# A change to a kernel

A Trainium2 kernel in Tile. Each change is traced through the code before it is run; then its result is given, and at the end why.

## The inputs

From the reference program:

~~~python
kernel_name = 'mk_gnn_preln_d2_gnn_r16_5e939a'
~~~

The reference program's inputs, by name, type and shape:

~~~text
x: float32 [6250, 256]
src: int32 [106250]
dst: int32 [106250]
edge_type_8: int32 [106250]
L0_gnn_W_rel: float32 [3, 8, 256, 256]
L0_gnn_W_root: float32 [3, 256, 256]
L0_gnn_bias: float32 [3, 256]
L1_gnn_Wv: float32 [256, 256]
L1_gnn_bv: float32 [256]
L1_gnn_wq: float32 [256]
L1_gnn_bq: float32 []
L1_gnn_wk: float32 [256]
L1_gnn_bk: float32 []
~~~

## The kernel

This version passes the check below. Parts that the changes do not touch are left out, as marked.

~~~python
import math
from contextlib import ExitStack
import concourse.bass as bass
import concourse.tile as tile
from concourse import mybir
from concourse.bass import ds
from concourse.masks import make_identity
from concourse._compat import with_exitstack
F32 = mybir.dt.float32
BF16 = mybir.dt.bfloat16
I32 = mybir.dt.int32
AF = mybir.ActivationFunctionType
ALU = mybir.AluOpType
AX = mybir.AxisListType
PSUM = bass.MemoryType.PSUM
DRAM = bass.MemoryType.DRAM
P = 128
KS = 19
NO_NODE = 1 << 20
MASKED = -1.0e30
FLOOR = -1.0e29
EPS = 1e-5
# ... lines 23 to 28 stand in the diff
GP = 4
STEP = 135
LEAD = 4
WIDE = 191
BITS = 6
# ... lines 34 to 49 stand in the diff
    x: bass.AP,
    src: bass.AP,
    dst: bass.AP,
    edge_type: bass.AP,
    w_rel: bass.AP,
    w_root: bass.AP,
    bias: bass.AP,
    wv: bass.AP,
    bv: bass.AP,
    wq: bass.AP,
    bq: bass.AP,
    wk: bass.AP,
    bk: bass.AP,
    out: bass.AP,
    spare: bass.AP,
):
    nc = tc.nc
    N, D = x.shape
    E = src.shape[0]
    L, R = w_rel.shape[0], w_rel.shape[1]
    KH = D // P
    NT = -(-N // P)
    BP = -(-E // (P * KS))
    EP = BP * KS
    NB = P * BP
    HX = D + 1
    groups = [list(range(g, min(g + 4, NT))) for g in range(0, NT, 4)]
    def rows(t: int) -> int:
        return min(P, N - t * P)
    consts = ctx.enter_context(tc.tile_pool(name="consts", bufs=1))
    dram = ctx.enter_context(tc.tile_pool(name="dram", bufs=1, space=DRAM))
    accp = ctx.enter_context(tc.tile_pool(name="accp", bufs=1))
# ... lines 82 to 84 left out
    nc.gpsimd.iota(iota_n, pattern=[[1, P]], base=0, channel_multiplier=0,
# ... lines 86 to 88 left out
    etab = dram.tile([NB + P, 3 * KS], I32)
    xr = dram.tile([N, R * D], F32)
    hx = dram.tile([N, HX], F32)
    xr_rows = xr.rearrange("n (r e) -> (n r) e", e=D)
    first0 = consts.tile([1, NT], I32)
    first = consts.tile([1, NT], I32)
    span_i = consts.tile([1, 1], I32)
    with tc.tile_pool(name="prep", bufs=1) as prep, \
            tc.tile_pool(name="prep_ps", bufs=1, space=PSUM) as prep_ps:
        def load_edges(name: str, a: bass.AP, fill: int):
            s = prep.tile([P, EP], I32, name=name)
# ... lines 100 to 113 left out
        et = prep.tile([P, BP, 3, KS], I32)
        nc.vector.scalar_tensor_tensor(et[:, :, 0, :], src_s, float(R), typ_s,
                                       op0=ALU.mult, op1=ALU.add)
        nc.vector.tensor_copy(et[:, :, 1, :], src_s)
        nc.vector.tensor_copy(et[:, :, 2, :], dst_s)
        nc.sync.dma_start(etab[0:NB, :].rearrange("(p b) w -> p (b w)", b=BP),
                          et.rearrange("p b s k -> p (b s k)"))
        pad = prep.tile([P, 3 * KS], I32)
        nc.vector.memset(pad[:, :2 * KS], 0)
        nc.vector.memset(pad[:, 2 * KS:], NO_NODE)
        nc.sync.dma_start(etab[NB:NB + P, :], pad)
# ... lines 125 to 132 left out
        for t_, base, step, n, mult in ((begins, 0, P, NT, 0), (ends, P, P, NT, 0),
                                        (up, 1, 1, BP, BP), (down, NB, -1, BP, -BP)):
            nc.gpsimd.iota(t_, pattern=[[step, n]], base=base, channel_multiplier=mult,
                           allow_small_or_imprecise_dtypes=True)
        shape = [P, NT, BP]
# ... lines 138 to 165 left out
    def windows(body):
        nc.vector.tensor_copy(first, first0)
        with tc.For_i(0, span, P):
            with tc.tile_pool(name="ewp", bufs=4) as ewp:
                for t in range(NT):
                    at = nc.sync.value_load(first[0:1, t:t + 1], min_val=0, max_val=NB)
# ... lines 172 to 184 left out
    def load_x(pool, ts: list[int]):
        xt = pool.tile([P, 4, D], F32, name="xt")
# ... lines 187 to 216 left out
    with tc.tile_pool(name="weights", bufs=2) as wp:
# ... lines 218 to 227 left out
        def transform(pool, ps_pool, t: int, ht: bass.AP, weights):
            wr, wo, bb = weights
            xs = pool.tile([P, R * D], F32, name="xs")
            for g in range(R // 2):
# ... lines 232 to 235 left out
                to = xs[:, 2 * g * D:(2 * g + 2) * D]
# ... lines 237 to 246 left out
        with tc.tile_pool(name="tw", bufs=2) as tw, \
                tc.tile_pool(name="tps", bufs=2, space=PSUM) as tps:
            for ts in groups:
                xt = load_x(tw, ts)
# ... lines 251 to 253 left out
        for l in range(L):
            if l + 1 < L:
                weights = load_weights(l + 1)
            with tc.tile_pool(name="sw", bufs=2) as sw, \
                    tc.tile_pool(name="sps", bufs=2, space=PSUM) as sps:
                def add_messages(t: int, ew, local):
                    msg = sw.tile([P, KS, D], F32, name="msg", bufs=1)
                    for j in range(KS):
                        gather(msg[:, j, :], xr_rows, ew[:, j:j + 1])
                    hot = sw.tile(by_edge, F32, name="hot")
# ... lines 264 to 271 left out
            if l + 1 < L:
                with tc.tile_pool(name="tw", bufs=2) as tw, \
                        tc.tile_pool(name="tps", bufs=2, space=PSUM) as tps:
# ... lines 275 to 282 left out
    for to, of in ((bv_s, bv), (wq_s, wq), (wk_s, wk)):
# ... lines 284 to 286 left out
    for to, of in ((bq_s, bq), (bk_s, bk)):
# ... lines 288 to 295 left out
    with tc.tile_pool(name="hw", bufs=3) as hw, \
            tc.tile_pool(name="hps", bufs=2, space=PSUM) as hps:
        for ts in groups:
            xt = load_x(hw, ts)
# ... lines 300 to 319 left out
    with tc.tile_pool(name="aw", bufs=2) as aw, \
            tc.tile_pool(name="aps", bufs=2, space=PSUM) as aps:
        chunks = [list(range(g, min(g + 4, KS))) for g in range(0, KS, 4)]
        def attend(t: int, ew, local):
# ... lines 324 to 333 left out
            for js in chunks:
                pq = aps.tile([P, 4, P], F32, name="pq", bufs=3)
                for i, j in enumerate(js):
# ... lines 337 to 352 left out
            nc.vector.tensor_scalar(s, s, corr, part, op0=ALU.mult, op1=ALU.add)
            po = aps.tile([P, D], F32, name="po")
            for js in chunks:
                pe = aps.tile([P, 4, P], F32, name="pe", bufs=3)
                for i, j in enumerate(js):
                    nc.tensor.transpose(pe[:, i, :], c[:, j * P:(j + 1) * P], ident)
                ex = aw.tile([P, 4, P], F32, name="ex", bufs=3)
                if js[0] % 8:
                    nc.scalar.copy(ex[:, :len(js), :], pe[:, :len(js), :])
                else:
                    nc.vector.tensor_copy(ex[:, :len(js), :], pe[:, :len(js), :])
                for i, j in enumerate(js):
# ... lines 365 to 367 left out
            nc.vector.scalar_tensor_tensor(v, v, corr, po, op0=ALU.mult, op1=ALU.add)
# ... lines 369 to 371 left out
    for ts in groups:
        for t in ts:
            nc.vector.scalar_tensor_tensor(val[:, t, :], val[:, t, :], s_n[:, t:t + 1],
                                           acc[:, t, :], op0=ALU.mult, op1=ALU.add)
# ... lines 376 to 400 left out
):
    nc = tc.nc
    N, D = x.shape
    E = src.shape[0]
    L, R = w_rel.shape[0], w_rel.shape[1]
    KH = D // P
    HX = D + 1
    NT = -(-N // P)
    NG = E // GE
    REST = E - NG * GE
    KR = -(-math.ceil(REST * (1 - N / E) + 4) // P) if REST else 0
    NC = NG * GK + KR
    PB = GP * GK
    NB = -(-NC // PB)
    NW = -(-(NC - LAST) // CW) + 1
    NLONG = NC - LAST - (NW - 1) * (CW - 1)
    NS = NW - 1 - NLONG
# ... lines 418 to 427 stand in the diff
    keep = ctx.enter_context(tc.tile_pool(name="keep", bufs=1))
    dram = ctx.enter_context(tc.tile_pool(name="tables", bufs=1, space=DRAM))
    ident = keep.tile([P, P], F32)
    make_identity(nc, ident)
    up_s = keep.tile([P, WMAX], F32)
    nc.gpsimd.iota(up_s, pattern=[[1, WMAX]], base=0, channel_multiplier=0,
                   allow_small_or_imprecise_dtypes=True)
    eps = keep.tile([P, 1], F32)
    nc.vector.memset(eps, EPS)
    tab = [dram.tile([N + P, 3 * D], BF16, name=f"tab{i}") for i in range(L)]
    hx = dram.tile([N + P, HX], F32, name="hx")
    xa = dram.tile([N + P, D], F32, name="xa")
    src_t = keep.tile([P, NC], I32)
    seg = keep.tile([P, NC], F32)
    seg_p = keep.tile([P, NW], F32)
    loc = keep.tile([P, NC], F32)
    loc_p = keep.tile([P, NW], F32)
    own = keep.tile([P, NC], BF16)
# ... lines 446 to 451 stand in the diff
    def by_window(a: bass.AP):
        return [(slice(w, w + n), a[:, c:c + n * k].rearrange("p (t k) -> p t k", k=k), k)
                for w, n, c, k in runs]
    def in_front(a: bass.AP):
        for w, n, c, k in runs:
            i = 0 if w else 1
            yield (slice(w + i, w + n), a[:, c - 1 + i * k:c + (n - 1) * k:k])
    raw_k = [n // 2 for n in sizes]
    raws = ctx.enter_context(tc.tile_pool(name="raws", bufs=1)).tile([P, NW, 1, D], F32)
    first = ctx.enter_context(ExitStack())
    nw = first.enter_context(tc.tile_pool(name="nw", bufs=3))
    with tc.tile_pool(name="prep", bufs=1) as prep, \
            tc.tile_pool(name="prep_ps", bufs=1, space=PSUM) as prep_ps:
        WL = WIDE + 2
        LB = NG // GP
        def load_edges(name: str, a: bass.AP, front: int, fill: int, eng):
            s = prep.tile([PB, NB, WL], I32, name=name)
            nc.vector.memset(s[:, 0, :LEAD], front)
            nc.vector.memset(s[:, LB, :], fill)
            def load(to: bass.AP, g: int, i: int, dims):
                at = a.offset + g * GE + i * STEP - LEAD
                eng.dma_start(to, bass.AP(tensor=a.tensor, offset=at, ap=dims))
# ... lines 474 to 491 left out
        first_d = prep.tile([PB, NB], I32)
# ... lines 493 to 498 left out
        dst_r = load_edges("dst_r", dst, -1, N, nc.sync)
        typ_r = load_edges("typ_r", edge_type, 0, 0, nc.scalar)
        src_r = load_edges("src_r", src, -1, N, nc.scalar)
        col = prep.tile([PB, 8], F32)
        nc.gpsimd.iota(lane, pattern=[[0, 1]], base=0, channel_multiplier=1,
                       allow_small_or_imprecise_dtypes=True)
        place, t0 = col[:, 0:1], col[:, 1:2]
        nc.vector.tensor_copy(place, lane[:PB])
        for h in range(1, GP):
            nc.vector.tensor_scalar(t0, lane[:PB], h * GK - 0.5, -float(GK), op0=ALU.is_ge,
                                    op1=ALU.mult)
            nc.vector.tensor_add(place, place, t0)
        not_first = prep.tile([PB, 1], I32)
        nc.vector.tensor_scalar(not_first, place, 0.5, -1.0, op0=ALU.is_ge, op1=ALU.mult)
        not_last = prep.tile([PB, 1], I32)
# ... lines 514 to 517 left out
        nc.vector.tensor_scalar(off, place, float(STEP - P), float(-LEAD - OWN), op0=ALU.mult,
                                op1=ALU.add)
        low = prep.tile([PB, NB], I32)
        nc.vector.tensor_scalar(low, first_d, off, None, op0=ALU.add)
        dif = prep.tile([PB, NB, WIDE + 1], I32)
        nc.vector.tensor_tensor(dif, dst_r[:, :, 1:], dst_r[:, :, :WIDE + 1], ALU.subtract)
        ahead = prep.tile([PB, NB, WIDE], I32)
        nc.vector.tensor_tensor(ahead, dst_r[:, :, :WIDE],
                                low.unsqueeze(2).to_broadcast([PB, NB, WIDE]), ALU.subtract)
        tag = prep.tile([PB, NB, WIDE + 1], I32, name="tag")[:, :, :WIDE]
        nc.vector.scalar_tensor_tensor(tag, ahead, 8.0, typ_r[:, :, :WIDE], op0=ALU.mult,
                                       op1=ALU.add)
        nxt = prep.tile([PB, NB, WIDE], I32, name="nxt")
        nc.vector.scalar_tensor_tensor(nxt, typ_r[:, :, 1:WIDE + 1], 1.0, dif[:, :, 1:],
                                       op0=ALU.add, op1=ALU.mult)
        nc.vector.scalar_tensor_tensor(tag, nxt, 512.0, tag, op0=ALU.mult, op1=ALU.add)
# ... lines 534 to 536 left out
        some = prep.tile([PB, NB, WIDE], I32)
# ... lines 538 to 540 left out
        for part, m in ((slice(0, LEAD), not_first),
                        (slice(GE - (GK - 1) * STEP + LEAD, WIDE), not_last)):
            w_ = word[0][:, :, part]
            nc.vector.tensor_tensor(w_, w_, m.unsqueeze(2).to_broadcast(
                [PB, NB, part.stop - part.start]), ALU.bitwise_and)
        nc.vector.tensor_scalar(some[:, LB, :], dst_r[:, LB, :WIDE], float(N), -1.0,
# ... lines 547 to 549 left out
        with tc.tile_pool(name="moves", bufs=1, space=PSUM) as mps:
            n = WIDE
            for k in range(BITS):
                a, z = word[k % 2], word[(k + 1) % 2]
                m = mps.tile([PB, NB, WIDE + 1], I32, name="m")
# ... lines 555 to 564 left out
        for name, shift, mask in (("src", 14, (1 << 13) - 1), ("at", 0, (OWN + 63) * 8),
                                  ("rel", 0, 7), ("own", 9, 15)):
            i_ = prep.tile([PB, NB, P], I32, name="i_", bufs=2)
            nc.vector.tensor_scalar(i_, done, shift, mask, op0=ALU.logical_shift_right,
                                    op1=ALU.bitwise_and)
            f = prep.tile([PB, NB, P], F32, name=f"{name}_f")
            nc.scalar.copy(f, i_)
            parts_f[name] = f
        def turned(name: str):
            for b in range(0, NB, 4):
                pt = prep_ps.tile([P, 4 * PB], F32, name="turn", bufs=3)
                c0, c1 = b * PB, min((b + 4) * PB, NC)
                for i in range(b, min(b + 4, NB)):
                    n = min(PB, NC - i * PB)
                    nc.tensor.transpose(pt[:, (i - b) * PB:(i - b) * PB + n],
                                        parts_f[name][:n, i, :], ident[:n, :n])
                yield pt[:, :c1 - c0], slice(c0, c1)
        for pt, cs in turned("src"):
            nc.vector.tensor_scalar_min(src_t[:, cs], pt, float(N - 1))
        for t in range(NW):
# ... lines 585 to 588 left out
        low_f = prep.tile([PB, NB], F32)
        nc.vector.tensor_scalar_mul(low_f, low, float(R))
        diag = prep.tile([PB, NB, PB], F32)
        nc.vector.tensor_tensor(
            diag[:PB], ident[:PB, :PB].unsqueeze(1).to_broadcast([PB, NB, PB]),
            low_f[:PB].unsqueeze(2).to_broadcast([PB, NB, PB]), ALU.mult)
        ones = prep.tile([P, P], F32)
        nc.vector.memset(ones, 1.0)
        low_b = prep.tile([P, NC], F32, name="low_b")
        flat = diag.rearrange("p b c -> p (b c)")
        for c0 in range(0, NC, 4 * PB):
            c1 = min(c0 + 4 * PB, NC)
            pb = prep_ps.tile([P, 4 * PB], F32, name="turn", bufs=3)
            nc.tensor.matmul(pb[:, :c1 - c0], ones[:PB], flat[:PB, c0:c1], start=True, stop=True)
            nc.scalar.copy(low_b[:, c0:c1], pb[:, :c1 - c0])
        dst_t = prep.tile([P, NC], F32)
        seg_t = prep.tile([P, NC], F32)
        for pt, cs in turned("at"):
            nc.vector.tensor_tensor(dst_t[:, cs], pt, low_b[:, cs], ALU.add)
        for pt, cs in turned("rel"):
            nc.vector.tensor_tensor(seg_t[:, cs], pt, dst_t[:, cs], ALU.add)
        for pt, cs in turned("own"):
            nc.scalar.copy(own[:, cs], pt)
        front = prep.tile([1, NW], F32)
        nc.vector.memset(front[:, 0:1], -1.0)
        for at, view, k in by_window(dst_t):
            nc.vector.tensor_scalar_mul(base[:, at], view[0:1, :, 0], 1.0 / R)
# ... lines 616 to 626 stand in the diff
        wides = {}
        for n in ranges:
            lows[n] = prep.tile([P, n], F32, name=f"lows{n}")
            lows_n[n] = keep.tile([P, n], F32, name=f"lows_n{n}")
# ... lines 631 to 639 stand in the diff
            shape = [P, at.stop - at.start, n]
# ... lines 641 to 648 stand in the diff
                                    ALU.subtract)
        nc.vector.memset(loc_p[:, 0:1], -1.0)
        nc.vector.memset(seg_p[:, 0:1], -1.0)
        for at, view in in_front(dst_t):
# ... lines 653 to 663 stand in the diff
        def at_most(a: bass.AP, most: float):
            v = next(vs)
            v = viol[:a.shape[0], v:v + 1]
            nc.vector.tensor_reduce(v, a, AX.X if len(a.shape) == 2 else AX.XY, ALU.max)
            nc.vector.tensor_scalar_add(v, v, -(most + 0.5))
        def at_least(a: bass.AP, least: float):
            v = next(vs)
            v = viol[:a.shape[0], v:v + 1]
            nc.vector.tensor_reduce(v, a, AX.X if len(a.shape) == 2 else AX.XY, ALU.min)
            nc.vector.tensor_scalar(v, v, -1.0, least - 0.5, op0=ALU.mult, op1=ALU.add)
        def count_of():
            i = next(ns)
            return counts[:, i:i + 1]
        at_most(over, -1.0)
        scr = prep.tile([P, NC], F32, name="low_b")
        nc.vector.scalar_tensor_tensor(scr, seg, float(-4 * OWN), seg, op0=ALU.is_gt, op1=ALU.mult)
        at_least(scr, 0.0)
        wide = prep.tile([PB, NB, WIDE], F32, name="nxt")
        least = prep.tile([PB, NB, WIDE + 1], F32, name="tag")
        nc.scalar.activation(least, dif, AF.Relu, scale=-1.0, accum_out=count_of())
        nc.scalar.activation(least, dif, AF.Relu, bias=minus[:PB], accum_out=count_of())
# ... lines 685 to 687 left out
        nc.vector.scalar_tensor_tensor(wide, dif[:, :, :WIDE], 1.0, dif[:, :, 1:], op0=ALU.mult,
                                       op1=ALU.mult, accum_out=count_of())
        nc.vector.tensor_scalar_add(counts, counts, -0.5)
        for rows_, bs in ((PB, slice(0, LB)), (NG % GP * GK + KR, slice(LB, LB + 1))):
            at_least(ahead[:rows_, bs, 0], float(OWN))
            at_most(ahead[:rows_, bs, WIDE - 1], float(OWN + (1 << BITS) - 1))
        end = GE - 1 - (GK - 1) * STEP + LEAD
        for rows_, bs in ((PB, slice(0, LB)), (NG % GP * GK, slice(LB, LB + 1))):
            if rows_:
                t_ = prep.tile([PB, NB], F32, name="t_", bufs=2)
                nc.vector.tensor_scalar(t_[:rows_, bs], ahead[:rows_, bs, end], -1.0,
                                        float(OWN + end - (P - 1)), op0=ALU.mult, op1=ALU.add)
                nc.vector.tensor_scalar(t_[:rows_, bs], t_[:rows_, bs], is_last[:rows_], None,
                                        op0=ALU.mult)
# ... lines 702 to 707 stand in the diff
        row = prep.tile([1, NW], F32)
        nc.vector.tensor_sub(row[:, :NW - 1], base[:, 1:], base[:, :NW - 1])
        at_most(row[:, :NW - 1], float(P))
        at_most(base[:, 0:1], 0.0)
        at_most(base[:, NW - 2:NW - 1], float(N - P))
        at_most(base[:, NW - 1:NW], float(N - 1))
        at_least(base[:, NW - 1:NW], float(N - spans[LAST]))
        bad = prep.tile([P, 1], F32)
        nc.vector.tensor_reduce(bad, viol, AX.X, ALU.max)
        bad_ps = prep_ps.tile([P, P], F32)
        nc.tensor.transpose(bad_ps, bad.to_broadcast([P, P]), ident)
        bad_m = prep.tile([1, 1], F32)
        nc.vector.tensor_reduce(bad_m, bad_ps[0:1, :], AX.X, ALU.max)
        bad_f = prep.tile([1, 1], F32)
# ... lines 722 to 724 left out
        nc.vector.tensor_add(lane_w, lane, base_b[:, NW - 1:NW])
        nc.vector.tensor_copy(last_i, lane_w)
        nc.vector.tensor_scalar_min(lane_w, lane_w, float(N - 1))
        nc.vector.tensor_copy(last_c, lane_w)
    def moments(pool, xt: bass.AP, n: int, m: int = P):
        mv = pool.tile([P, 4, 2], F32, name="mv")
        for i in range(n):
            st = pool.tile([P, 6], F32, name="st")
            nc.vector.bn_stats(st[:m], xt[:m, i, :])
# ... lines 734 to 739 left out
    nc.scalar.dma_start(tab[0][N:N + P, :], zero)
    zero_f = nw.tile([P, HX], F32, bufs=1)
    nc.gpsimd.memset(zero_f, 0.0)
    nc.scalar.dma_start(hx[N:N + P, :], zero_f)
    for ts in groups:
        n = len(ts)
        xt = nw.tile([P, 4, D], F32, name="xt", bufs=6)
        whole = rows(ts[-1]) == P
        if whole:
            nc.sync.dma_start(
                xt[:, :n, :],
                x[ts[0] * P:(ts[-1] + 1) * P, :].rearrange("(t p) d -> p t d", p=P))
        else:
            nc.vector.memset(xt[:, n - 1, :], 0.0)
            for i, t in enumerate(ts):
                nc.sync.dma_start(xt[:rows(t), i, :], x[t * P:t * P + rows(t), :])
        mv, rstd = moments(nw, xt, n)
# ... lines 757 to 760 left out
        for i in range(n):
            nc.scalar.activation(xt[:, i, :], xt[:, i, :], AF.Relu, bias=shift[:, i:i + 1],
                                 scale=rstd[:, i:i + 1])
        hml = nw.tile([P, 4, 3, D], BF16, name="hml")
        nc.scalar.copy(hml[:, :n, 0, :], xt[:, :n, :])
        nc.vector.tensor_sub(xt[:, :n, :], xt[:, :n, :], hml[:, :n, 0, :])
        nc.scalar.copy(hml[:, :n, 1, :], xt[:, :n, :])
        nc.vector.tensor_sub(hml[:, :n, 2, :], xt[:, :n, :], hml[:, :n, 1, :])
# ... lines 769 to 772 left out
        else:
            for i, t in enumerate(ts):
# ... lines 775 to 777 left out
    def ordered_path():
        cst = path.enter_context(tc.tile_pool(name="cst", bufs=1))
        cps = path.enter_context(tc.tile_pool(name="cps", bufs=1, space=PSUM))
        up = cps.tile([P, WMAX], F32)
        nc.vector.tensor_copy(up, up_s)
        k_n = cst.tile([P, NW], F32)
        loops = cst.tile([P, NW, P], BF16)
        wv_s = cst.tile([P, KH, D], F32)
        bv_s = cst.tile([P, D], F32)
        bs = path.enter_context(tc.tile_pool(name="bs", bufs=3))
        def gather(to: bass.AP, table: bass.AP, index: bass.AP):
            nc.gpsimd.indirect_dma_start(
                out=to, out_offset=None, in_=table[:N, :],
                in_offset=bass.IndirectOffsetOnAxis(ap=index, axis=0))
        def at_base(t: int, after: bass.AP):
            first = bs.tile([1, 1], I32, name="first")
            nc.vector.scalar_tensor_tensor(first, after[0:1, 0:1], 0.0, base[:, t:t + 1],
                                           op0=ALU.mult, op1=ALU.add)
            return nc.sync.value_load(first[0:1, 0:1], min_val=0,
                                      max_val=N - P if t < NW - 1 else N - 1)
        with ExitStack() as s:
            s.enter_context(tc.manual_schedule())
# ... lines 800 to 810 stand in the diff
            STEPS = UPTO + 3
            heads = []
            for name in ("q", "k"):
                heads.append([one.tile([P, D], F32, name=f"w{name}"),
# ... lines 815 to 820 stand in the diff
            nc.vector.tensor_copy(ident_b, ident)
            def load_weights(l: int):
                wr = wp.tile([P, KH, R, D], F32, name="wr")
                for k in range(KH):
                    nc.scalar.dma_start(
                        wr[:, k], w_rel[l, :, k * P:(k + 1) * P, :].rearrange("r p e -> p r e"))
                wo = wp.tile([P, KH, D], F32, name="wo")
                nc.scalar.dma_start(wo, w_root[l].rearrange("(k p) e -> p k e", p=P))
                bb = wp.tile([P, D], F32, name="bb")
                nc.scalar.dma_start(bb, rows_bcast(bias[l], D))
                return wr, wo, bb
            def load_head():
                nc.scalar.dma_start(wv_s, wv.rearrange("(k p) e -> p k e", p=P))
                nc.scalar.dma_start(bv_s, rows_bcast(bv, D))
                for (w, b, _, _), w_of, b_of in zip(heads, (wq, wk), (bq, bk)):
                    nc.scalar.dma_start(w, rows_bcast(w_of, D))
                    nc.scalar.dma_start(b, rows_bcast(b_of, 1))
            def turn_heads():
                for w, b, u, c in heads:
                    scr = rp.tile([P, D], F32, name="scr")
                    col = rp.tile([P, KH], F32, name="col")
                    diag = rp.tile([P, KH, P], F32, name="x_t", bufs=2)
                    pt = ops.tile([P, KH, P], F32, name="pt")
                    for h in range(KH):
# ... lines 845 to 849 left out
                        nc.tensor.matmul(pt[:, h, :], ones_p, diag[:, h, :], start=(h == 0),
                                         stop=(h == KH - 1), skip_group_check=True)
                    nc.scalar.copy(u, pt.rearrange("p h f -> p (h f)"))
# ... lines 853 to 855 left out
            def norm_split(msg: bass.AP, xr: bass.AP):
                mv, std = moments(rp, xr, 1)
                yield
                nc.vector.reciprocal(std[:, :1], std[:, :1])
                rstd = std
                v = xr[:, 0, :]
                nc.vector.tensor_scalar(v, v, mv[:, 0, 0:1], rstd[:, 0:1], op0=ALU.subtract,
                                        op1=ALU.mult)
                nc.scalar.activation(msg[:, 0, :], v, AF.Relu)
                yield
                nc.vector.scalar_tensor_tensor(v, v, 0.0, msg[:, 0, :], op0=ALU.max,
                                               op1=ALU.subtract)
                nc.scalar.copy(msg[:, 1, :], v)
                yield
                nc.vector.tensor_sub(msg[:, 2, :], v, msg[:, 1, :])
                yield
# ... lines 872 to 887 stand in the diff
                    if k % 2:
# ... lines 889 to 898 stand in the diff
                        nc.tensor.matmul(pt[:, k, :m], xt[:m, i, k * P:(k + 1) * P],
# ... lines 900 to 918 stand in the diff
                last = l + 1 == L
                if last and x0 is None:
                    x0 = rp.tile([P, D], F32, name="x0")
                    nc.sync.dma_start(x0, x[ds(at, P), :])
                for _ in range(FROM):
                    yield
                parts = UPTO - FROM
                todo = [(r, h) for r in range(R) for h in range(KH)] + [(R, h) for h in range(KH)]
                po = ops.tile([P, D], F32, name="po")
                done = 0
                for i in range(parts):
                    upto = len(todo) * (i + 1) // parts
                    for r, h in todo[done:upto]:
                        if r < R:
                            nc.tensor.matmul(po[:m], ag[:, h, r, :m], wr[:, h, r, :],
                                             start=(r == 0 and h == 0), stop=False,
                                             skip_group_check=True)
                        else:
                            nc.tensor.matmul(po[:m], x_t[:, h, :m], wo[:, h, :], start=False,
                                             stop=(h == KH - 1), skip_group_check=True)
                    done = upto
                    yield
                v = rp.tile([P, D], F32, name="v")
                nc.vector.tensor_add(v[:m], po[:m], bb[:m])
                if not last:
                    hml = rp.tile([P, 3, D], BF16, name="hml")
                    nc.scalar.activation(hml[:m, 0, :], v[:m], AF.Relu)
                    yield
                    nc.vector.scalar_tensor_tensor(v[:m], v[:m], 0.0, hml[:m, 0, :], op0=ALU.max,
                                                   op1=ALU.subtract)
                    nc.scalar.copy(hml[:m, 1, :], v[:m])
                    yield
                    nc.vector.tensor_sub(hml[:m, 2, :], v[:m], hml[:m, 1, :])
                    nc.sync.dma_start(tab[l + 1][ds(at, m), :],
# ... lines 953 to 955 left out
                nc.vector.scalar_tensor_tensor(x1[:m, 0, :], v[:m], 0.0, x0[:m], op0=ALU.max,
                                               op1=ALU.add)
                mv, rstd = moments(rp, x1, 1, m)
                nc.sync.dma_start(xa[ds(at, m), :], x1[:m, 0, :])
                yield
# ... lines 961 to 967 left out
                yield
                scr = rp.tile([P, D], F32, name="scr")
                qk = rp.tile([P, 2], F32, name="qk")
                for c, (_, _, u, off) in enumerate(heads):
                    nc.vector.scalar_tensor_tensor(scr[:m], row[:m, :D], 1.0, u[:m], op0=ALU.mult,
                                                   op1=ALU.mult, accum_out=qk[:m, c:c + 1])
                    to = k_n[:m, t:t + 1] if c else row[:m, D:HX]
                    nc.vector.tensor_add(to, qk[:m, c:c + 1], off[:m])
                    if c == 0:
                        nc.sync.dma_start(hx[ds(at, m), :], row[:m])
            order = [(t, k) for t in range(NW) for k in range(sizes[t])]
            for _ in count_loops(0):
                pass
            for l in range(L):
# ... lines 982 to 984 left out
                hots: list[tuple[bass.AP, bass.AP | None]] = []
                def make_hots():
# ... lines 987 to 989 left out
                    hot_p = None
                    if k == 0 and t > 0:
                        hot_p = op.tile([P, R], BF16, name="hot_p", bufs=3)
                        nc.vector.tensor_scalar(hot_p, up[:, :R], seg_p[:, t:t + 1], None,
                                                op0=ALU.is_equal)
                    width = R * max(hi - lo for lo, hi in ranges[sizes[t]][k:k + n])
                    pair = op.tile([P, 2, WMAX], BF16, name="hots", bufs=5)
                    nc.vector.tensor_tensor(
                        pair[:, :n, :width], up[:, :width].unsqueeze(1).to_broadcast([P, n, width]),
                        seg[:, i:i + n].unsqueeze(2).to_broadcast([P, n, width]), ALU.is_equal)
                    for j in range(n):
                        hots.append((pair[:, j, :], hot_p if j == 0 else None))
                while len(hots) < AHEAD:
                    make_hots()
# ... lines 1004 to 1010 stand in the diff
                                            max_val=N - P if t < NW - 1 else N - 1)
                    m = spans[sizes[t]]
                    xt = rp.tile([P, 3, D], BF16, name="xt", bufs=2)
                    nc.sync.dma_start(xt[:m].rearrange("p s d -> p (s d)"),
                                      tab[l][ds(at, m), :])
                    own_of[t] = (at, xt)
                load_own(0)
                for i, (t, k) in enumerate(order):
# ... lines 1019 to 1055 stand in the diff
                        msg = mp.tile([P, 3, D], BF16, name="msg")
                        gather(msg.rearrange("p s d -> p (s d)"), tab[l], src_t[:, i:i + 1])
                    if len(hots) < min(i + AHEAD, len(order)):
# ... lines 1059 to 1074 stand in the diff
                            made = norm_split(raw_m, raws[:, t])
                        for _ in range(-(-4 // raw_k[t]) if k >= raw_k[t] - 4 else 0):
# ... lines 1077 to 1084 stand in the diff
                        for f in list(unfinished):
                            if next(f, "done") == "done":
                                unfinished.remove(f)
                    if l == L - 1 and i == CW // 2:
                        turn_heads()
                    if k == n - 1:
                        unfinished.append(finish(l, at, x_t, x0, ag, weights, t))
                for c in to_copy:
                    evacuate(*c)
                for f in unfinished:
                    for _ in f:
                        pass
        with ExitStack() as s:
            mp = s.enter_context(tc.tile_pool(name="heads", bufs=48))
            ep = s.enter_context(tc.tile_pool(name="edges", bufs=6))
            cp = s.enter_context(tc.tile_pool(name="logits", bufs=2))
            rp = s.enter_context(tc.tile_pool(name="rows2", bufs=2))
            aps = s.enter_context(tc.tile_pool(name="aps", bufs=1, space=PSUM))
            NE = CW + 2
            ahead = None
            for t in range(NW):
                n, m = sizes[t], spans[sizes[t]]
                refs = [] if ahead is None else [(ahead, loc_p[:, t:t + 1])]
                for k in range(n):
                    c = first_c[t] + k
                    msg = mp.tile([P, HX], F32, name="head")
                    gather(msg, hx, src_t[:, c:c + 1])
                    refs.append((msg, loc[:, c:c + 1]))
                ahead = refs[-1][0]
                mine = rp.tile([P, HX], F32, name="mine")
                refs.append((mine, lane))
                chunks = [list(range(g, min(g + 4, len(refs)))) for g in range(0, len(refs), 4)]
# ... lines 1117 to 1122 left out
                for g, js in enumerate(chunks):
                    pq = aps.tile([P, 4, P], F32, name="pq", bufs=3)
                    for i, j in enumerate(js):
# ... lines 1126 to 1128 left out
                        if j == 0:
                            at = at_base(t, other)
                            xt = rp.tile([P, D], F32, name="xt")
                            nc.sync.dma_start(xt[:m], xa[ds(at, m), :])
                            nc.vector.tensor_add(xt[:m], xt[:m], bv_s[:m])
                            nc.sync.dma_start(mine, hx[ds(at, P), :])
# ... lines 1135 to 1139 left out
                    to = c_t[:m, js[0] * P:(js[-1] + 1) * P]
                    nc.scalar.activation(to, flat, AF.Identity, scale=SLOPE, bias=k2)
                    nc.vector.tensor_reduce(tops[:m, g:g + 1], flat, AX.X, ALU.max)
                    nc.vector.scalar_tensor_tensor(to, flat, k1, to, op0=ALU.add, op1=ALU.max)
# ... lines 1144 to 1146 left out
                nc.vector.tensor_scalar(m2, top, SLOPE, k2, op0=ALU.mult, op1=ALU.add)
                nc.vector.scalar_tensor_tensor(neg, top, k1, m2, op0=ALU.add, op1=ALU.max)
# ... lines 1149 to 1152 left out
                for g, js in enumerate(chunks):
                    pe = aps.tile([P, 4, P], F32, name="pe", bufs=2)
                    for i, j in enumerate(js):
# ... lines 1156 to 1158 left out
                    if g % 2:
                        nc.scalar.copy(ex[:, :len(js), :m], pe[:, :len(js), :m])
                    else:
                        nc.vector.tensor_copy(ex[:, :len(js), :m], pe[:, :len(js), :m])
                    for i, j in enumerate(js):
# ... lines 1164 to 1195 left out
def kernel(**inputs):
# ... lines 1197 to 1203 left out
    for name in _INS:
# ... lines 1205 to 1208 left out
        args.append(nc.dram_tensor(f"in_{name}_dram", a.shape, _mybir.dt.from_np(a.dtype),
                                   kind="ExternalInput").ap())
    shape = inputs["x"].shape
# ... lines 1212 to 1216 left out
~~~

## The check

Each version is built for the chip and then run in the instruction-level simulator with its race detector on. The run must end, and the outputs must be finite and agree with the reference within bounds. A version can fail by a data race, a semaphore race, a deadlock, NaN or inf, wrong values, a read of memory that it has not written, or a refusal by the build. The simulator fills memory that was never written with NaN and refuses most reads of bytes that still belong to an earlier tile. Tile gives a tile its slot at its first write; tiles of one tag take their slots in the order in which the code first writes them, while other ready work may be reordered; a deadlock over slots is found when the kernel is built.

## Change 1, to the kernel above

~~~diff
--- before.py
+++ after.py
@@ -23,6 +23,7 @@
 SLOPE = 0.2
 CW = 14
 LAST = 5
+PART = 5
 SPREAD = 4.25
 GE = 4336
 GK = 32
@@ -34,16 +35,10 @@
 OWN = 1024
 def rows_bcast(src: bass.AP, n: int) -> bass.AP:
     return bass.AP(tensor=src.tensor, offset=src.offset, ap=[[0, P], [1, n]])
-def node_ranges(n: int, mean: float) -> list[tuple[int, int]]:
-    wander = math.sqrt(mean - 1.0) / mean**1.5
-    out = []
-    for k in range(n):
-        a, b = P * k, P * (k + 1)
-        lo = math.floor(a / mean - SPREAD * wander * math.sqrt(a) - 1.5)
-        hi = math.ceil(b / mean + SPREAD * wander * math.sqrt(b) + 1.5)
-        out.append((max(lo, 0) if k else 0, min(hi, P)))
-    out[-1] = (out[-1][0], P if out[-1][1] > P // 2 else P // 2)
-    return out
+def nodes_before(e: int, mean: float) -> tuple[int, int]:
+    wander = SPREAD * math.sqrt(mean - 1.0) / mean**1.5 * math.sqrt(e)
+    return (max(math.floor(e / mean - wander - 1.5), 0) if e else 0,
+            math.ceil(e / mean + wander + 1.5) if e else 0)
 def general_path(
     ctx: ExitStack,
     tc: tile.TileContext,
@@ -418,10 +413,20 @@
     runs = [(0, NLONG, 0, CW), (NLONG, NS, NLONG * CW, CW - 1), (NW - 1, 1, NC - LAST, LAST)]
     sizes = [k for _, n, _, k in runs for _ in range(n)]
     first_c = [sum(sizes[:t]) for t in range(NW)]
-    ranges = {k: node_ranges(k, NC * P / N) for k in (CW, CW - 1, LAST)}
-    spans = {k: ranges[k][-1][1] for k in ranges}
-    SEG = R * P
-    WMAX = R * max(b - a for n in ranges for a, b in ranges[n])
+    NA = -(-CW // PART)
+    mean = NC * P / N
+    near = [(nodes_before(P * k, mean)[0], nodes_before(P * k + P, mean)[1]) for k in range(PART)]
+    far = [nodes_before(P * PART * a, mean) for a in range(NA)]
+    ranges = {n: [near[k % PART] for k in range(n)] for n in (CW, CW - 1, LAST)}
+    ranges_w = {n: [(far[k // PART][0] + near[k % PART][0],
+                     min(far[k // PART][1] + near[k % PART][1], P)) for k in range(n)]
+                for n in ranges}
+    spans = {n: P if n > PART else P // 2 for n in ranges}
+    for n in ranges:
+        ranges_w[n][-1] = (ranges_w[n][-1][0], spans[n])
+    LANES = far[-1][1] + near[-1][1]
+    WMAX = R * max(b - a for a, b in near)
+    WMAX_W = max(b - a for n in ranges for a, b in ranges_w[n])
     groups = [list(range(g, min(g + 4, NT))) for g in range(0, NT, 4)]
     def rows(t: int) -> int:
         return min(P, N - t * P)
@@ -446,6 +451,7 @@
     lane = keep.tile([P, 1], F32)
     base = keep.tile([1, NW], F32)
     base_i = keep.tile([1, NW], I32)
+    part_i = keep.tile([1, NA, NW], I32)
     last_i = keep.tile([P, 1], I32)
     last_c = keep.tile([P, 1], I32)
     bad_i = keep.tile([1, 1], I32)
@@ -616,11 +622,22 @@
         for at, view in in_front(dst_t):
             nc.vector.tensor_scalar_mul(front[:, at], view[0:1, :], 1.0 / R)
         nc.vector.tensor_copy(base_i, base)
-        b_ps = prep_ps.tile([P, NW], F32)
-        nc.tensor.matmul(b_ps, ones[0:1], base, start=True, stop=True)
+        firsts = prep.tile([1, NA, NW], F32)
+        nc.vector.memset(firsts[:, 1:, NW - 1:], 0.0)
+        nc.vector.tensor_copy(firsts[:, 0, :], base)
+        for at, view, k in by_window(dst_t):
+            for a in range(1, -(-k // PART)):
+                nc.vector.tensor_scalar_mul(firsts[:, a, at], view[0:1, :, a * PART], 1.0 / R)
+        part_f = prep.tile([1, NA, NW], F32)
+        nc.vector.tensor_tensor(part_f, firsts, base.unsqueeze(1).to_broadcast([1, NA, NW]),
+                                ALU.subtract)
+        nc.vector.tensor_copy(part_i, part_f)
+        b_ps = prep_ps.tile([P, NA, NW], F32)
+        nc.tensor.matmul(b_ps.rearrange("p a w -> p (a w)"), ones[0:1],
+                         firsts.rearrange("p a w -> p (a w)"), start=True, stop=True)
         base_b = prep.tile([P, NW], F32)
-        nc.vector.tensor_copy(base_b, b_ps)
-        seg_b = prep.tile([P, NW], F32)
+        nc.vector.tensor_copy(base_b, b_ps[:, 0, :])
+        seg_b = prep.tile([P, NA, NW], F32)
         nc.vector.tensor_scalar_mul(seg_b, b_ps, float(R))
         lows = {}
         lows_n = {}
@@ -631,9 +648,9 @@
             wides[n] = prep.tile([P, n], F32, name=f"wides{n}")
             for k, (lo, hi) in enumerate(ranges[n]):
                 nc.gpsimd.memset(lows[n][:, k:k + 1], float(R * lo))
-                nc.gpsimd.memset(lows_n[n][:, k:k + 1], float(lo))
+                nc.gpsimd.memset(lows_n[n][:, k:k + 1], float(ranges_w[n][k][0]))
                 nc.gpsimd.memset(wides[n][:, k:k + 1], float(R * (hi - lo)))
-        over = prep.tile([P, NC], F32)
+        over = prep.tile([PB, NB, P], F32, name="src_f").rearrange("p b c -> p (b c)")[:, :NC]
         for (at, l_v, n), (_, d_v, _), (_, sg_v, _), (_, st_v, _), (_, o_v, _) in zip(
                 by_window(loc), by_window(dst_t), by_window(seg), by_window(seg_t),
                 by_window(over)):
@@ -641,8 +658,12 @@
             nc.vector.scalar_tensor_tensor(
                 l_v, d_v, 1.0 / R, base_b[:, at].unsqueeze(2).to_broadcast(shape),
                 op0=ALU.mult, op1=ALU.subtract)
-            nc.vector.tensor_tensor(sg_v, st_v, seg_b[:, at].unsqueeze(2).to_broadcast(shape),
-                                    ALU.subtract)
+            for k in range(0, n, PART):
+                z = min(k + PART, n)
+                nc.vector.tensor_tensor(
+                    sg_v[:, :, k:z], st_v[:, :, k:z],
+                    seg_b[:, k // PART, at].unsqueeze(2).to_broadcast(shape[:2] + [z - k]),
+                    ALU.subtract)
             nc.vector.tensor_tensor(sg_v, sg_v, lows[n].unsqueeze(1).to_broadcast(shape),
                                     ALU.subtract)
             nc.vector.tensor_tensor(o_v, sg_v, wides[n].unsqueeze(1).to_broadcast(shape),
@@ -653,11 +674,11 @@
             nc.vector.scalar_tensor_tensor(loc_p[:, at], view, 1.0 / R, base_b[:, at],
                                            op0=ALU.mult, op1=ALU.subtract)
         for at, view in in_front(seg_t):
-            nc.vector.tensor_tensor(seg_p[:, at], view, seg_b[:, at], ALU.subtract)
-        viol = prep.tile([P, 20], F32)
+            nc.vector.tensor_tensor(seg_p[:, at], view, seg_b[:, 0, at], ALU.subtract)
+        viol = prep.tile([P, 24], F32)
         nc.vector.memset(viol, -1.0)
-        counts = viol[:PB, 16:20]
-        vs = iter(range(16))
+        counts = viol[:PB, 20:24]
+        vs = iter(range(20))
         ns = iter(range(4))
         minus = prep.tile([P, 1], F32)
         nc.vector.memset(minus, -1.0)
@@ -702,6 +723,9 @@
                 at_most(t_[:rows_, bs], 0.0)
         if REST:
             at_most(first_d[:, LB:LB + 1], float(N - (REST - KR * P)))
+        for a in range(1, NA):
+            at_least(part_f[:, a, :NW - 1], float(far[a][0]))
+            at_most(part_f[:, a, :NW - 1], float(far[a][1]))
         row = prep.tile([1, NW], F32)
         nc.vector.tensor_sub(row, front, base)
         at_most(row, -1.0)
@@ -800,11 +824,10 @@
             wp = s.enter_context(tc.tile_pool(name="weights", bufs=1))
             mp = s.enter_context(tc.tile_pool(name="msgs", bufs=26))
             op = s.enter_context(tc.tile_pool(name="hots", bufs=2))
-            xp = s.enter_context(tc.tile_pool(name="owns", bufs=1))
             ap_ = s.enter_context(tc.tile_pool(name="aggs", bufs=2))
             rp = s.enter_context(tc.tile_pool(name="rows", bufs=1))
             one = s.enter_context(tc.tile_pool(name="ones", bufs=1))
-            gps = s.enter_context(tc.tile_pool(name="gps", bufs=4, space=PSUM))
+            gps = s.enter_context(tc.tile_pool(name="gps", bufs=2, space=PSUM))
             ops = s.enter_context(tc.tile_pool(name="ops", bufs=1, space=PSUM))
             AHEAD = 5
             FROM, UPTO = 2, CW - 3
@@ -815,6 +838,8 @@
                               one.tile([P, 1], F32, name=f"b{name}"),
                               one.tile([P, D], F32, name=f"u{name}"),
                               one.tile([P, 1], F32, name=f"c{name}")])
+            zeros = one.tile([P, KH, R, LANES - P], F32)
+            nc.vector.memset(zeros, 0.0)
             ones_p = one.tile([P, P], F32)
             nc.vector.memset(ones_p, 1.0)
             ident_b = one.tile([P, P], BF16)
@@ -872,16 +897,16 @@
             def count_loops(t: int):
                 n = sizes[t]
                 c0 = first_c[t]
-                width = max(hi - lo for lo, hi in ranges[n])
+                width = max(hi - lo for lo, hi in ranges_w[n])
                 rel = op.tile([P, CW], F32, name="rel")
                 nc.vector.tensor_sub(rel[:, :n], loc[:, c0:c0 + n], lows_n[n])
-                hot = op.tile([P, CW, WMAX // R], BF16, name="hot_n")
+                hot = op.tile([P, CW, WMAX_W], BF16, name="hot_n")
                 nc.vector.tensor_tensor(
                     hot[:, :n, :width], up[:, :width].unsqueeze(1).to_broadcast([P, n, width]),
                     rel[:, :n].unsqueeze(2).to_broadcast([P, n, width]), ALU.is_equal)
                 yield
                 pl = ops.tile([P, P], F32, name="pl")
-                for k, (lo, hi) in enumerate(ranges[n]):
+                for k, (lo, hi) in enumerate(ranges_w[n]):
                     nc.tensor.matmul(pl[:, lo:hi], own[:, c0 + k:c0 + k + 1].to_broadcast([P, P]),
                                      hot[:, k, :hi - lo], start=(k == 0), stop=(k == n - 1),
                                      skip_group_check=True)
@@ -889,10 +914,9 @@
                         yield
                 nc.scalar.copy(loops[:, t, :spans[n]], pl[:, :spans[n]])
                 yield
-            def own_rows(t: int, xt: bass.AP):
+            def own_rows(t: int, xt: bass.AP, ag: bass.AP):
                 m = spans[sizes[t]]
                 x_t = rp.tile([P, KH, P], F32, name="x_t", bufs=2)
-                by = xp.tile([P, KH, R, P], F32, name="by")
                 pt = ops.tile([P, KH, P], F32, name="pt")
                 for k in range(KH):
                     for i in range(3):
@@ -900,19 +924,19 @@
                                          ident_b[:m, :m], start=(k == 0 and i == 0),
                                          stop=(k == KH - 1 and i == 2), skip_group_check=True)
                 nc.scalar.copy(x_t[:, :, :m], pt[:, :, :m])
-                yield x_t, by
+                if m == P:
+                    nc.scalar.copy(ag[:, :, :, P:], zeros)
+                yield x_t
                 for r in range(R):
                     nc.vector.scalar_tensor_tensor(
-                        by[:, :, r, :m], loops[:, t, :m].unsqueeze(1).to_broadcast([P, KH, m]),
+                        ag[:, :, r, :m], loops[:, t, :m].unsqueeze(1).to_broadcast([P, KH, m]),
                         float(r + 1), x_t[:, :, :m], op0=ALU.is_equal, op1=ALU.mult)
-                    if r % 2:
-                        yield x_t, by
-            def evacuate(banks, half: int, ag: bass.AP, by: bass.AP):
-                for h in range(KH):
-                    ns = slice(half * (P // 2), (half + 1) * (P // 2))
-                    nc.vector.tensor_tensor(
-                        ag[:, h, :, ns], banks[half][h].rearrange("p (n r) -> p r n", r=R),
-                        by[:, h, :, ns], ALU.add)
+                    if r % 3 == 2:
+                        yield x_t
+            def evacuate(bank, ag: bass.AP, at, m: int):
+                to = ag[:, :, :, :m] if at is None else ag[:, :, :, ds(at, m)]
+                nc.vector.tensor_tensor(
+                    to, to, bank[:, :, :R * m].rearrange("p h (n r) -> p h r n", r=R), ALU.add)
             def finish(l: int, at, x_t: bass.AP, x0, ag: bass.AP, weights, t: int):
                 wr, wo, bb = weights
                 m = spans[sizes[t]]
@@ -1004,7 +1028,7 @@
                 ahead = None
                 unfinished = []
                 to_copy = []
-                banks = begun = ag = x0 = x_t = by = rows_of = counts = None
+                bank = part_at = ag = x0 = x_t = rows_of = counts = None
                 own_of = {}
                 def load_own(t: int):
                     at = nc.sync.value_load(base_i[0:1, t:t + 1], min_val=0,
@@ -1019,37 +1043,23 @@
                     n = sizes[t]
                     final = t == NW - 1
                     lo, hi = ranges[n][k]
-                    halves = [b for b in range(2) if R * lo < (b + 1) * SEG // 2
-                              and R * hi > b * SEG // 2]
                     if k == 0:
                         at, xt = own_of.pop(t)
-                        rows_of = own_rows(t, xt)
+                        ag = ap_.tile([P, KH, R, LANES], F32, name="ag")
+                        rows_of = own_rows(t, xt, ag)
                         counts = count_loops(t + 1) if l == 0 and not final else iter(())
                         if l == L - 1 and final:
                             x0 = one.tile([P, D], F32, name="x0_last")
                             gather(x0, x, last_c)
-                        banks = [None, None]
-                        begun = [False, False]
-                        ag = ap_.tile([P, KH, R, P], F32, name="ag")
-                    for b in halves:
-                        if banks[b] is None:
-                            banks[b] = [gps.tile([P, SEG // 2], F32, name="bank")
-                                        for _ in range(KH)]
-                    def add(msg, hot, lo: int, hi: int):
-                        cuts = [(max(lo, b * SEG // 2), min(hi, (b + 1) * SEG // 2), b)
-                                for b in range(2)]
-                        cuts = [c for c in cuts if c[0] < c[1]]
+                    if k % PART == 0:
+                        bank = gps.tile([P, KH, P * R // 2], F32, name="bank")
+                    def add(msg, hot, lo: int, hi: int, begin: bool):
                         for h in range(KH):
                             for s_ in range(3):
-                                w = msg[:, s_, h * P:(h + 1) * P]
-                                for a, z, b in cuts:
-                                    nc.tensor.matmul(
-                                        banks[b][h][:, a - b * SEG // 2:z - b * SEG // 2], w,
-                                        hot[:, a - lo:z - lo],
-                                        start=(not begun[b] and s_ == 0), stop=False,
-                                        skip_group_check=True)
-                        for _, _, b in cuts:
-                            begun[b] = True
+                                nc.tensor.matmul(
+                                    bank[:, h, lo:hi], msg[:, s_, h * P:(h + 1) * P],
+                                    hot[:, :hi - lo], start=(begin and s_ == 0), stop=False,
+                                    skip_group_check=True)
                     if l == 0 and k == raw_k[t]:
                         msg = raw_m
                     else:
@@ -1059,16 +1069,18 @@
                         make_hots()
                     hot, hot_p = hots[i]
                     if hot_p is not None:
-                        add(ahead, hot_p, 0, R)
-                    add(msg, hot, R * lo, R * hi)
+                        add(ahead, hot_p, 0, R, True)
+                    add(msg, hot, R * lo, R * hi, k % PART == 0 and hot_p is None)
                     ahead = msg
                     for c in to_copy:
                         evacuate(*c)
                     to_copy = []
-                    if 0 in halves and (k == n - 1 or R * ranges[n][k + 1][0] >= SEG // 2):
-                        to_copy.append((banks, 0, ag, by))
-                    if k == n - 1 and banks[1] is not None:
-                        to_copy.append((banks, 1, ag, by))
+                    if k % PART == 0:
+                        part_at = None if k == 0 else nc.vector.value_load(
+                            part_i[0:1, k // PART, t:t + 1], min_val=far[k // PART][0],
+                            max_val=far[k // PART][1])
+                    if k % PART == PART - 1 or k == n - 1:
+                        to_copy.append((bank, ag, part_at, hi))
                     if l == 0:
                         if k == 0:
                             raw_m = op.tile([P, 3, D], BF16, name="raw_m", bufs=2)
@@ -1077,8 +1089,8 @@
                             next(made, None)
                         if k:
                             next(counts, None)
-                    for _ in range(0 if k == 0 else 2 if final else k == 1 or k >= 3):
-                        x_t, by = next(rows_of, (x_t, by))
+                    for _ in range(0 if k == 0 else 2 if final else 1):
+                        x_t = next(rows_of, x_t)
                     if k == CW // 2 and not final:
                         load_own(t + 1)
                     for _ in range(-(-STEPS // (n - 1)) if final else 1):
~~~

### Trace

1. The diff, in order.
- `PART = 5` is added, and `node_ranges` becomes `nodes_before`.
- `near`, `far`, `ranges`, `ranges_w`, `spans`, `LANES`, `WMAX` and `WMAX_W` are rebuilt.
- New `part_i` in `keep`; new `firsts` and `part_f` in `prep`; `b_ps` and `seg_b` grow to [P, NA, NW].
- `lows_n` takes its values from `ranges_w`; `over` moves to tag `src_f`.
- `seg` is taken relative to a part base; `seg_p` uses part 0.
- `viol` grows to 24 columns, with checks on `part_f`.
- Pool `owns` goes; `gps` goes from 4 to 2 slots; `zeros` is added.
- `count_loops` uses `ranges_w`; `own_rows` writes `ag`; `evacuate` adds in place at a register offset.
- The main loop takes one `bank` per part, a vector `value_load`, and a new pace for `rows_of`.

2. Sizes. The tag arithmetic packs `ahead, 8.0` with the relation masked by 7, and `1.0 / R` turns it back into nodes, so R = 8. `GE = 4336` edges fill 32·128 = 4096 slots. The printed inputs give E/N = 17, and NC = 785 chunks of 128 over 6250 nodes give a mean of about 16.1. Then 4.25·wander is about 0.256·sqrt(e).
- `near`: (0,13), (3,22), (10,31), (17,40), (24,48).
- `far`: (0,0), (31,48), (68,91).
- `LANES` is 139, `WMAX` 192, `WMAX_W` 50.

3. Does a part fit its bank tile? The tile is [P, KH, 512] fp32, and the highest column is 8·48 = 384. Each `h` begins 2048 bytes after the other, so each owns a PSUM bank. For KH = 2, two slots are four banks, as many as the old four one-bank slots. No matmul output crosses a bank.

4. Can one start clear another group's bits? `add` sets `start=(begin and s_ == 0)` once per `h`, and the Trainium skill's PSUM page says such a start clears the whole 2 KiB bank's bits. The two `h` lie in different banks. At t > 0, k = 0, `hot_p` begins with True over columns 0..7, and the next call receives False: columns 0..7 accumulate, while 8.. have clear bits and are overwritten. At k = 5 and 10 `hot_p` is None, so the ordinary call begins. Every new tile gets exactly one start per `h`.

5. Are all columns that `evacuate` reads written? Part 0 writes node ranges 0..13, 3..22, 10..31, 17..40 and 24..48, then reads :48. For n = 14 the third part is k = 10..13 and `hi` is `near[3][1]`; for n = 13 it is `near[2][1]`. Each range starts below the previous end, so no gap is left.

6. Is `ag` written before the first in-place add? In a 14-chunk window `next(rows_of, x_t)` runs at k = 1 (x_t and zero lanes), k = 2 (r 0..2), k = 3 (r 3..5) and k = 4 (r 6,7). Part 0 is appended at k = 4 and added at k = 5, before that trip's later calls. All 128 + 11 lanes exist by then. In the last window, two calls per trip finish r at k = 2 or 3; its add comes after the loop. It reads :48, inside the 64 lanes written, and `finish` reads :64.

7. Is the offset paired with its own bank? At k = 5, `evacuate` runs first and then `part_at` is loaded for part 1. At k = 9 the tuple stores that value. At k = 10 it is used, and only afterwards is part 2 loaded. At k = 13 part 2 is stored and added at the next window's k = 0, with the old `ag` inside the tuple. The maximum reach is 97 + 51 = 148 = `LANES`, so even the declared maximum stays inside.

8. Does `finish` read `ag` too early? It is appended at k = n - 1 and passes two yields from `FROM = 2`. The part 2 add is issued at next k = 0, before the first `next(f)`. The tail also runs `to_copy` before draining `unfinished`. The reads therefore depend on the adds in program order, and Tile sees those dependencies.

9. Can slots deadlock? Bank tile 3 (k = 10) needs tile 1, read at k = 5. The next window's tile at k = 0 needs the one read at k = 10; its k = 5 tile needs the one read at k = 0. Every release precedes the first write that needs it. The next-but-one window's `ag` is first written at its k = 1. The output matmuls of the window two earlier use `UPTO - FROM` = 9 parts after 2 yields, so they end inside the window between. No cycle appears.

10. Does cutting a node across parts lose or double edges? Within a window, every edge of its chunks goes once, to its own chunk's part, and `ag` sums; self-loops come in through `own_rows`. An edge whose node is a part base but which sits in the previous chunk lands through the previous part at the same absolute lane. The window seam still uses `seg_p` against `seg_b[:, 0, at]`. Lanes past 127 are accumulated but never read; the next window owns those nodes.

11. New rows in prep. `firsts` gets part 0 by copy, parts 1 and 2 for the long runs from `view[0:1, :, a * PART]`, and the last window by memset. Thus `b_ps`, `part_f` and `part_i` have no unwritten element. `seg_b[:, k // PART, at]` is [P, windows of the run], and its broadcast shape [P, windows of the run, z-k] fits: z-k is 5, 5, 4 or 3. `b_ps` is 3·NW fp32; 13-bit node ids bound NW near 70, so it stays under 2 KiB.

12. `over` under tag `src_f`: both are [PB, NB, P] fp32 with PB = 128, and NC ≤ NB·128. The printed reader of `parts_f["src"]` is `turned("src")`, which lies before the first write of `over`. Lines 585 to 588 are left out. `viol`: the four new checks bring the number to 18, inside `range(20)`, and the counts use 20..23.

13. Loops: `ranges_w` for k = 4..13 runs (24,48), (31,61), ..., (55,96), (68,104), (71,113), (78,122), (85,128), contiguous to 128; the last window ends (24,64). `hot` is 50 wide and `up` 192, so the slices exist.

14. Operand legality. The add takes one PSUM input and one SBUF input, with fp32 output in SBUF and three free dimensions; the skill names the layout as three 3-D patterns, and the partition count is carried apart. The zero copy on ScalarE has the same rank. Space: two `ag` grow about 5 KiB and `zeros` takes about 0.7 KiB, while `by` frees 8 KiB. `part_i` is written by VectorE and read by a VectorE register load, which Tile orders.

15. Weighing. No certain fault was found. The riskiest access is the in-place add at a register offset into `ag`. It is closed by `nc.scalar.copy(ag[:, :, :, P:], zeros)`, by the `r % 3 == 2` pace that ends at k = 4, and by the `far` bounds that sum to `LANES`. Residual risk lies in the builder's view of the 3-D pattern and of the vector register loads. The forecast is a pass.

Verdict before the run: it passes the check (chance of passing: 81 in 100).

### Result

The version passed the check.

## Why change 1 passed

A near version read memory that it had not written, or went out of bounds:

~~~text
RuntimeError: Attempt to read data for psum tensor pl_15077 (id: 328) accessed memory that's potentially conflicting with
  - pl_14805 (line 906, id: 322)
~~~

From that version to this one:

~~~diff
--- before.py
+++ after.py
@@ -423,4 +423,6 @@
                 for n in ranges}
     spans = {n: P if n > PART else P // 2 for n in ranges}
+    for n in ranges:
+        ranges_w[n][-1] = (ranges_w[n][-1][0], spans[n])
     LANES = far[-1][1] + near[-1][1]
     WMAX = R * max(b - a for a, b in near)
~~~

The easiest place to break is `pl` in `count_loops`. Its matmuls write only `pl[:, lo:hi]` for each entry of `ranges_w[n]`, but `nc.scalar.copy(loops[:, t, :spans[n]], pl[:, :spans[n]])` reads every column up to `spans[n]`. The windows of 13 chunks end at `far[2][1] + near[2][1]` = 91 + 31 = 122, while their span is 128, and the last window of 5 chunks ends at `near[4][1]`, 48, while its span is `P // 2` = 64. `ranges_w[n][-1] = (ranges_w[n][-1][0], spans[n])` stretches the last matmul to the span, 128 or 64. Its extra `hot` columns exist, being 50 wide in a 13-chunk window and 40 in the last window, out of 50, and they hold comparison results.

Without that line, columns 122 to 127 of a 13-chunk window's new `pl`, and columns 48 to 63 of the 5-chunk window's, still belong to an earlier `pl` tile, whose slot in the pool `ops` the new one reuses. The message names exactly this: a read of `pl_15077` that conflicts with `pl_14805`. It does not name the window; the first 13-chunk one is likely, since it comes before the 5-chunk one and its last range ended at 122 against a span of 128, while the 14-chunk windows reach 128 through `min(..., P)`. The old kernel was protected by `out[-1] = (out[-1][0], P if out[-1][1] > P // 2 else P // 2)`, which this change removes.

The rule, that for most reads the columns read must have been written under the present tile, comes from the stated check and the message. The aggregation path needs no such stretch, because `evacuate` reads only up to the `hi` of the last chunk in the part.

The trace in hindsight. Step 13 came nearest: it computed (24,64) and coverage to 128. It never set these beside the read `pl[:, :spans[n]]`, so the risk that the near version met was not closed there, and step 15 called another access the riskiest.

Step 14, "two `ag` grow about 5 KiB", is false: 2·8·11·4 = 704 bytes each, 1408 for two. Step 6, "finish r at k = 2 or 3", is loose: two calls per trip finish at k = 2. Step 7, "The maximum reach is 97 + 51 = 148", is false: the largest offset is 91 and the part there has at most four chunks, so its `hi` is `near[3][1]`, 40, and the reach is 131; the bound `LANES`, 139, holds all the same. Step 10, "never read", is false: the in-place add reads those lanes; `finish` does not.

Step 3 rests on an assumed KH, step 12 partly on left-out lines. The pass settles the build's acceptance of the register-offset add and vector loads; chip behaviour is not run.

To carry over. When a change replaces the table of column ranges that matmuls write, compare the last range's end with the width that the evacuating copy reads, for each window size.
